# A change to a kernel

A Trainium2 kernel in raw Bass. Each change is traced through the code before it is run; then its result is given, and at the end why.

## The inputs

The reference program's inputs, by name, type and shape:

~~~text
x: float32 [6250, 256]
src: int32 [100000]
dst: int32 [100000]
edge_weight1: float32 [100000, 1]
L0_gnn_mW1: float32 [513, 256]
L0_gnn_mb1: float32 [256]
L0_gnn_ln_g: float32 [256]
L0_gnn_ln_b: float32 [256]
L0_gnn_mW2: float32 [256, 256]
L0_gnn_mb2: float32 [256]
L0_gnn_uW1: float32 [512, 256]
L0_gnn_ub1: float32 [256]
L0_gnn_uW2: float32 [256, 256]
L0_gnn_ub2: float32 [256]
L0_ffn_router_w: float32 [8, 256]
L0_ffn_w1: float32 [8, 256, 256]
L0_ffn_b1: float32 [8, 256]
L0_ffn_w2: float32 [8, 256, 256]
L0_ffn_b2: float32 [8, 256]
~~~

## The kernel

This version passes the check below. Parts that the changes do not touch are left out, as marked.

~~~python
from contextlib import ExitStack
import numpy as np
import concourse.bass as bass
from concourse import mybir
from concourse.alu_op_type import AluOpType as ALU
f32, bf16, i32 = mybir.dt.float32, mybir.dt.bfloat16, mybir.dt.int32
i16 = mybir.dt.int16
ACT = mybir.ActivationFunctionType
AX = mybir.AxisListType
P = 128
N, D, E, X = 6250, 256, 100000, 8
KC = D // P
NB = 125
BK = N // NB
EC = E // NB
CQ = 4
CF = 2 * CQ
GC = 50
NG = EC // GC
SB = 10
NS = GC // SB
GQ = (GC * NB + BK * (CQ - 1)) // CQ
KQ = -(-GQ // P)
LO = CQ * KQ
BX = BK + 1
CT = P // CQ
G = ((E + NG * BK * (CQ - 1)) // CQ + BK * (CT - 1)) // CT
PAIRS = -(-G // 2)
TB = 4
TAILS = -(-PAIRS // TB)
TR = 2 * TB
TP = TAILS
CH = G * CT
SPARE = KQ * P
TABP = -(-G // P)
LD = 11
PADT = 32
PADD = 16 + 2 * LD
MAGIC = float(0x5f3759df)
MSG = 14592
WORK = 17616
EPS = 1e-5
# ... lines 43 to 45 left out
PARTS = [slice(0, 80), slice(80, NB)]
TPARTS = [slice(0, 96), slice(96, TP)]
CB = 2
NC = GC // CB
RI = 4
RG = 4
AC = 10
NP2 = BK // 2
# ... lines 54 to 58 left out
class Step:
    def __init__(self, it, unroll, c):
        self.it, self.unroll, self.c = it, unroll, c
# ... lines 62 to 65 left out
    def of(self, scale=1, add=0):
        const = scale * self.c + add
        return const if isinstance(self.it, int) else self.it * (scale * self.unroll) + const
    def per(self, d, scale=1, add=0):
        const = scale * (self.c // d) + add
        return const if isinstance(self.it, int) else self.it * (scale * self.unroll // d) + const
    def mod(self, k):
        return self.c % k
    def within(self, n):
        return not isinstance(self.it, int) or 0 <= self.c < n
def pipeline(eng, n, depth, unroll, step, enter=None, peel=1):
    first = max(peel, -(-depth // unroll))
    last = (n - 1) // unroll
# ... lines 79 to 93 left out
def wait(eng, sem, value):
    if isinstance(value, int) and value <= 0:
        return
    eng.wait_ge(sem, value)
# ... lines 98 to 101 left out
def gnn_moe_kernel(nc, x, src, dst, edge_w, mW1, mb1, ln_g, ln_b, mW2, mb2, uW1, ub1, uW2, ub2,
                   router_w, w1, b1, w2, b2, out):
    ctx = ExitStack()
    with ctx:
        def sb(name, shape, dt=f32):
            return ctx.enter_context(nc.sbuf_tensor(name, shape, dt))
        def sem(name):
            return ctx.enter_context(nc.semaphore(name))
        ctx.enter_context(nc.allow_non_contiguous_dma(reason="small vectors laid along partitions"))
        recd = nc.dram_tensor("edge_records", (CH + NG * SPARE, CF), f32).ap()
        dstd = nc.dram_tensor("dst_half", (N, D), f32).ap()
        wcd = nc.dram_tensor("edge_weight_column", (3, D), bf16).ap()
        xsd = nc.dram_tensor("routed_tokens", (XT * P, XW), f32).ap()
        yd = nc.dram_tensor("expert_rows", (K2 * N + XD * P, D), f32).ap()
        xtabd = nc.dram_tensor("tile_experts", (P, 1), i32).ap()
# ... lines 117 to 124 stand in the diff
        W2c = sb("W2c", [P, KC, D])
        b2c = sb("b2c", [P, D])
        ub2b = sb("ub2b", [P, D])
        mv1 = sb("mv1", [P, BK, 2])
        ident = sb("ident", [P, P])
# ... lines 130 to 133 left out
        stage = sb("stage", [P, RG, KQ * CF])
        ps = ctx.enter_context(nc.psum_tensor("ps", [P, 8, 512], f32))
        at = [0]
        def cut(floats, shape=None, dt=f32, restart=False, **dims):
            if restart:
                at[0] = 0
            a = work[:, at[0]:at[0] + floats]
            at[0] += floats
            assert at[0] <= WORK
            a = a if dt == f32 else a.bitcast(dt)
            return a.rearrange(shape, **dims) if shape else a
# ... lines 145 to 154 left out
        at[0] = 0
        nch, lc, before, delta, step_of, lcp, fresh = [chunks() for _ in range(7)]
# ... lines 157 to 163 left out
        at[0] = 0
        hi1 = cut(RI * SB * P, "p (r c n) -> p r c n", r=RI, c=SB)
        lov = cut(RI * SB * 2 * LO, "p (r c n f) -> p r c n f", r=RI, c=SB, n=LO)
        assert at[0] == ring_end
        lo1 = cut(2 * SB * LO // 2, "p (r c n) -> p r c n", dt=bf16, r=2, c=SB)
        prod = cut(2 * GC // NS * BK, "p (r c b) -> p r c b", r=2, c=SB)
        val = cut(EC * 2, "p (c f) -> p c f", f=2)
        onesf = cut(P)
        onesh = cut(P // 2, dt=bf16)
# ... lines 173 to 177 left out
        ntile = cut(BK)
        ntilei = cut(BK, dt=i32)
# ... lines 180 to 192 stand in the diff
        at[0] = -(-max(at[0], MSG) // 16) * 16
        tabrow = work[0:1, at[0]:at[0] + PADT + P * TABP].bitcast(i32)
        tabdve = work[0:1, at[0] + PADT + P * TABP:at[0] + PADT + PADD + 2 * P * TABP].bitcast(i32)
        small = [cut(GC, dt=i32) for _ in range(4)]
# ... lines 197 to 217 stand in the diff
        recl = ring[0:TP, 0:2 * TF]
        relt = ring[0:TP, 2 * TF:3 * TF]
        dstt = ring[0:TP, 3 * TF:4 * TF]
# ... lines 221 to 231 left out
        x_in = sem("x_in")
        w_in = sem("w_in")
# ... lines 234 to 238 left out
        rk = sem("vector_chain")
# ... lines 240 to 245 left out
        blk_ready = sem("blk_ready")
        blk_out = sem("blk_out")
        blk_in = sem("blk_in")
        home_ready = sem("chunk_homes")
        rank_ps = sem("positions_summed")
        rank_taken = sem("positions_taken")
        lov_ready = sem("sort_operands")
        sorted_ps = sem("columns_sorted")
        staged = sem("chunks_staged")
        stat_mean = sem("row_means")
        stat_sq = sem("row_spreads")
        scat = [sem(f"scattered{i}") for i in range(RG)]
        scat_done = sem("scat_done")
        recl_in = sem("records_in")
# ... lines 260 to 262 left out
        cols_tr = sem("columns_turned")
        rel_copied = sem("rel_copied")
# ... lines 265 to 287 stand in the diff
                sp.dma_start(srci[e], src.rearrange("(p c) -> p c", p=NB)).then_inc(src_in, 16)
                sp.dma_start(dsti[e], dst.rearrange("(p c) -> p c", p=NB)).then_inc(edges_in, 16)
# ... lines 290 to 297 left out
                for t in range(0, BK, 10):
                    for p in PARTS:
                        sp.dma_start(agg[p, t:t + 10, :], xv[p, t:t + 10, :]).then_inc(x_in, 16)
                for h in range(2):
                    sp.dma_start(W1ab[:, :, h * D:(h + 1) * D],
                                 mW1[h * D:(h + 1) * D, :].rearrange("(k p) n -> p k n", p=P)).then_inc(w_in, 16)
                sp.dma_start(mb1b, mb1.partition_broadcast(P)).then_inc(w_in, 16)
                sp.dma_start(b2c[:, :], mb2.partition_broadcast(P)).then_inc(w_in, 16)
                sp.dma_start(ub2b[:, :], ub2.partition_broadcast(P)).then_inc(w_in, 16)
                sp.dma_start(lng, ln_g.rearrange("(k p) -> p k", p=P)).then_inc(w_in, 16)
                sp.dma_start(lnb, ln_b.rearrange("(k p) -> p k", p=P)).then_inc(w_in, 16)
                sp.dma_start(w1c[0:1], mW1[2 * D:2 * D + 1, :]).then_inc(w_in, 16)
                sp.dma_start(uW1h, uW1[0:D, :].rearrange("(k p) n -> p k n", p=P)).then_inc(u_in, 16)
                sp.wait_ge(wcol_ready, 1)
# ... lines 312 to 353 stand in the diff
            def _(pool):
                nc.gpsimd.memset(rec[:, :, :], 0.0).then_inc(zeros_set, 1)
# ... lines 356 to 358 left out
                nc.gpsimd.memset(ident[:, :], 0.0).then_inc(consts, 1)
                nc.gpsimd.memset(onesh, 1.0).then_inc(consts, 1)
# ... lines 361 to 372 left out
                nc.gpsimd.affine_select(out=ident[:, :], in_=ident[:, :], compare_op=ALU.not_equal, fill=1.0,
                                        base=0, pattern=[[-1, P]], channel_multiplier=1).then_inc(consts, 1)
# ... lines 375 to 380 stand in the diff
                    i = g % RG
                    pool.wait_ge(staged, g + 1)
                    for k in range(KQ):
                        nc.gpsimd.indirect_dma_start(
                            recd, bass.IndirectOffsetOnAxis(ap=home[:, g, k:k + 1], axis=0),
# ... lines 386 to 391 stand in the diff
            @block.vector
            def _(dve):
                done = [0]
                def link(ins):
                    done[0] += 1
                    ins.then_inc(rk, 1)
                    dve.wait_ge(rk, done[0])
# ... lines 399 to 442 left out
                v.tensor_tensor(tt[64:65], lc[64:65, :, 0:BK], step_of[64:65, :, 0:BK], ALU.subtract).then_inc(lc_ready, 1)
# ... lines 444 to 451 left out
                link(v.tensor_tensor_scan(start, onesf[:, 0:BK], ntile, 0.0, ALU.mult, ALU.add))
                link(v.tensor_tensor(start, start, ntile, ALU.subtract))
                ge = cmp.rearrange("p (k b) -> p k b", k=TABP)
# ... lines 455 to 461 stand in the diff
                link(v.tensor_copy(delta[:, :, BK], spare))
                link(v.tensor_copy(step_of[:, :, 0], delta[:, :, 0]))
                link(v.tensor_tensor(step_of[:, :, 1:BX], delta[:, :, 1:BX], delta[:, :, 0:BK], ALU.subtract))
# ... lines 465 to 473 left out
                made = [0]
                def positions(g):
                    dve.wait_ge(rank_ps, g + 1)
                    for s in range(NS + 1):
                        if s < NS:
                            v.tensor_tensor(prod[e, s % 2], one_hot(g)[e, s * SB:(s + 1) * SB, :],
                                            ps[e, s, 0:SB * BK].rearrange("p (c b) -> p c b", c=SB),
                                            ALU.mult).then_inc(rank_taken, 1)
# ... lines 482 to 492 left out
                def operands(g, s):
                    m = g * NS + s
                    r = m % RI
                    wait(dve, sorted_ps, m - RI + 1)
                    wait(dve, lov_ready, m - 1)
                    cols = slice(s * SB, (s + 1) * SB)
                    v.tensor_tensor(lo1[e, m % 2], lof[e, cols].unsqueeze(2).to_broadcast([NB, SB, LO]),
                                    iota_f[e, 0:LO].unsqueeze(1).to_broadcast([NB, SB, LO]), ALU.is_equal).then_inc(rk, 1)
# ... lines 501 to 504 left out
                    done[0] += 1
                    dve.wait_ge(rk, one)
# ... lines 507 to 539 stand in the diff
                                    ALU.mult).then_inc(w2g_ready, 1)
                    v.tensor_scalar(lnbb[:, k], onesf, lnb[:, k:k + 1], None, ALU.mult).then_inc(w2g_ready, 1)
                dve.wait_ge(w2m_ready, 1)
                for k in range(KC):
# ... lines 544 to 551 stand in the diff
                link(v.tensor_scalar(relt.bitcast(i32), packi, 13, None, ALU.arith_shift_right))
                link(v.tensor_scalar(packi, packi, (1 << 13) - 1, None, ALU.bitwise_and))
# ... lines 554 to 562 left out
                link(v.tensor_tensor(wres, wres, rowf[:, 2], ALU.subtract))
                v.tensor_copy(rowf[:, 3], wres).then_inc(rows_ready, 1)
                dve.wait_ge(cols_tr, 2)
# ... lines 566 to 593 stand in the diff
                    act.wait_ge(tt_ps, NG // 2 * (h + 1))
                    nc.scalar.activation(tt[0:NC, NG // 2 * h:NG // 2 * (h + 1), :],
                                         ps[0:NC, 6 + h, 0:NG // 2 * BK].rearrange("p (g b) -> p g b", b=BK),
                                         ACT.Copy).then_inc(tt_ready, 1)
                def mean(t):
                    nc.scalar.activation(ps[e, 7, 0:D], agg[e, t, :], ACT.Copy, scale=-1.0 / D,
                                         accum_out=negm[e, t:t + 1]).then_inc(stat_mean, 1)
                def spread(t):
                    act.wait_ge(stat_mean, t + 1)
# ... lines 603 to 646 stand in the diff
                def position_sums(g):
                    wait(pe, rank_taken, g * NS)
# ... lines 649 to 672 left out
                for h in range(2):
                    pe.wait_ge(tt_ready, h + 1)
# ... lines 675 to 695 stand in the diff
                for k in range(KC):
# ... lines 697 to 702 stand in the diff
                        last = t_.transpose(ps[:, 2 * q + k // 4, k % 4 * TP:(k % 4 + 1) * TP], cols[:, k * P:(k + 1) * P],
# ... lines 704 to 736 stand in the diff
        NEWTON = 3
# ... lines 738 to 752 left out
        tmp = cut(NB8 * 2, "p (r u) -> p r u", r=NB8)
        def messages():
            n_pairs, n_tails = PAIRS, TAILS
            own = []
            def sem(name):
                own.append(nc.alloc_semaphore(name=name))
                return own[-1]
# ... lines 760 to 774 left out
            with nc.Block() as block:
                @block.sync
                def _(sp):
                    def step(m):
                        r = m.mod(RO)
                        wait(sp, pe_steps, m.of(TB, TB - RO * TB))
                        cols = bass.ds(m.of(2 * TB * P), 2 * TB * P)
                        sp.dma_start(ohT[0:NB, r], srcd[0, cols].partition_broadcast(NB)).then_inc(rows_in[r], 16)
                        sp.dma_start(ohT[NB:P, r], wtd[:, cols]).then_inc(rows_in[r], 16)
# ... lines 784 to 795 left out
                    def step(m):
                        if m.within(n_pairs):
                            gather(m)
                    pipeline(pool, n_pairs, 0, RB, step, peel=2)
                @block.vector
                def _(dve):
# ... lines 802 to 807 left out
                    regs = [v.alloc_register(f"block_of_tile{j}") for j in range(16)]
                    offs = [None] * 16
# ... lines 810 to 814 left out
                    def norm(b, k, last):
# ... lines 816 to 823 left out
                        if k == 0:
                            ins = v.scalar_tensor_tensor(out=tmp, in0=ssum[:, now], scalar=1.0 / D ** 2, in1=ssum[:, now],
                                                         op0=ALU.mult, op1=ALU.mult)
                        elif k == 1:
                            ins = v.scalar_tensor_tensor(out=var, in0=ssq[:, now], scalar=1.0 / D, in1=tmp,
                                                         op0=ALU.mult, op1=ALU.subtract)
                        elif k == 2:
                            ins = v.tensor_scalar(var, var, 0.0, EPS, ALU.max, ALU.add)
# ... lines 832 to 839 left out
                        elif t == 1:
                            ins = v.tensor_tensor(tmp, tmp, hvar, ALU.mult)
                        else:
                            ins = v.scalar_tensor_tensor(out=y, in0=tmp, scalar=1.5, in1=y, op0=ALU.add, op1=ALU.mult)
# ... lines 844 to 903 left out
                def _(act):
                    def step(m):
# ... lines 906 to 919 left out
                        if a.within(n_pairs):
                            act.wait_ge(pre_sb, a.of(1, 1))
                            wait(act, nrm, a.per(NB8, LINKS, -LINKS))
# ... lines 923 to 932 left out
                def _(pe):
# ... lines 934 to 944 stand in the diff
                            if m.mod(TB) == 0:
                                pe.wait_ge(ohT_ready, m.per(TB, 1, 1))
                            wait(pe, pre_sb, m.of(1, -1))
                            for u in range(2):
                                o = offs[2 * m.mod(8) + u]
# ... lines 950 to 956 stand in the diff
                            pe.wait_ge(sT_ready, a.of(1, 1))
# ... lines 958 to 980 left out
                    pipeline(pe, n_pairs, LG, 8, step, enter, peel=2)
# ... lines 982 to 988 stand in the diff
            wat[0] += floats
# ... lines 990 to 1015 left out
        cut(0, restart=True)
# ... lines 1017 to 1077 left out
                def step(m):
                    a = m - UA
                    if a.within(NP2):
                        wait(sp, y1b_ready, a.of(1, -1))
                        sp.dma_start(un[a.mod(2)], ud[bass.ds(a.of(), 1)].rearrange("t p k u n -> (t p) k (u n)")).then_inc(un_in[a.mod(2)], 16)
                    s = m.mod(RP)
                    if m.within(NP2):
                        wait(sp, xh_ready, m.of(1, 1 - RP))
                        rows = x[bass.ds(m.of(2 * NB), 2 * NB), :].rearrange("(u p) f -> p u f", p=NB)
                        for p in PARTS:
                            sp.dma_start(xp[s][p], rows[p]).then_inc(xp_in[s], 16)
                        empty_slots(m)
# ... lines 1090 to 1108 left out
                def step(m):
                    a = m - U2
                    if a.within(NP2):
                        pool.wait_ge(var3_ready, a.of(1, 1))
                        nc.gpsimd.tensor_tensor(mv3[n_, bass.ds(a.of(2), 2), 1], var3[a.mod(2)][n_], half3[n_], ALU.pow).then_inc(rstd3_ready, 1)
# ... lines 1114 to 1262 left out
        cut(0, restart=True)
# ... lines 1264 to 1314 left out
                def link(ins):
                    done[0] += 1
                    ins.then_inc(tk, 1)
                    dve.wait_ge(tk, done[0])
# ... lines 1319 to 1379 left out
        RX, RY, RS = 8, 4, 4
        L1, L2H, L2 = 1, 2, 3
        cut(0, restart=True)
# ... lines 1383 to 1389 left out
        hT = cut(2 * 2 * D, "p (r n) -> p r n", r=2)
# ... lines 1391 to 1414 left out
                def step(m):
                    r = m.mod(RX)
                    wait(sp, y_out[m.mod(RY)], m.per(RY, 32, -32))
                    sp.dma_start(xs[:, r], xsd[bass.ds(m.of(2 * P), 2 * P), :].rearrange("(u p) w -> p u w", p=P)).then_inc(xs_in[r], 16)
# ... lines 1419 to 1428 left out
                def step(m):
                    y = m - L2
                    if y.within(XP):
                        r = y.mod(RY)
                        wait_apart(pool, yb_ready, y.of(1, 1), passed_pool)
                        for u in range(2):
                            pool.indirect_dma_start(yd, bass.IndirectOffsetOnAxis(ap=xsr[:, y.mod(RX), u, D:XW], axis=0),
                                                    yb[:, r, u], None).then_inc(y_out[r], 16)
# ... lines 1437 to 1484 left out
                def step(m):
                    if m.within(XP):
                        act.wait_ge(xs_tr, m.of(1, 1))
                        wait(act, h_ps, m.of(1, -1))
                        nc.scalar.activation(xsT[:, m.mod(2)], ps[:, 0, :], ACT.Copy).then_inc(xsT_ready, 1)
                    a = m - L1
                    if a.within(XP):
                        act.wait_ge(hb_ready, a.of(1, 1))
                        wait(act, h_tr, a.of(1, -1))
                        nc.scalar.activation(hg[:, a.mod(2)], hb, ACT.Gelu).then_inc(hg_ready, 1)
                    a = m - L2H
                    if a.within(XP):
                        act.wait_ge(h_tr, a.of(1, 1))
                        wait(act, y_ps, a.of(1, -1))
                        nc.scalar.activation(hT[:, a.mod(2)], ps[:, 2, :], ACT.Copy).then_inc(hT_ready, 1)
# ... lines 1500 to 1554 left out
        cut(0, restart=True)
# ... lines 1556 to 1563 left out
                def step(m):
                    r = m.mod(RF)
                    wait(sp, acc_add, m.of(4, 4 - 4 * RF))
                    rows = yd[bass.ds(m.of(2 * NB * K2), 2 * NB * K2), :]
                    byrow = rows.rearrange("(u p k) n -> p u k n", p=NB, k=K2)
                    for p in PARTS:
                        sp.dma_start(yin[p, r], byrow[p]).then_inc(yin_in[r], 16)
# ... lines 1571 to 1573 left out
                def step(m):
                    r = m.mod(RF)
                    act.wait_ge(acc_add, m.of(4, 4))
                    rows = out[bass.ds(m.of(2 * NB), 2 * NB), :].rearrange("(u p) f -> p u f", p=NB)
                    for p in PARTS:
                        act.dma_start(rows[p], acc[p, r]).then_inc(o_out[r], 16)
# ... lines 1580 to 1585 left out
                def step(m):
                    r = m.mod(RF)
                    dve.wait_ge(yin_in[r], m.per(RF, 32, 32))
                    wait(dve, o_out[r], m.per(RF, 32, 0))
                    for k in range(K2):
                        for u in range(2):
                            t = bass.ds(m.of(2, u), 1)
                            if k:
                                dve.wait_ge(acc_add, m.of(4, u + 1))
                            before = acc[n_, r, u] if k else agg[n_, t, :].rearrange("p t f -> p (t f)")
                            v.scalar_tensor_tensor(out=acc[n_, r, u], in0=yin[n_, r, u, k], scalar=(m1, m2)[k][n_, t],
                                                   in1=before, op0=ALU.mult, op1=ALU.add).then_inc(acc_add, 1)
# ... lines 1598 to 1614 left out
~~~

## The check

Each version is built for the chip and then run in the instruction-level simulator with its race detector on. The run must end, and the outputs must be finite and agree with the reference within bounds. A version can fail by a data race, a semaphore race, a deadlock, NaN or inf, wrong values, a read of memory that it has not written, or a refusal by the build. The simulator fills memory that was never written with NaN and refuses most reads of bytes that still belong to an earlier tile.

## Change 1, to the kernel above

~~~diff
--- before.py
+++ after.py
@@ -117,8 +117,8 @@
         ud = nc.dram_tensor("update_node_half", (NP2, P, KC, 2, NB), f32).ap()
         srcd = nc.dram_tensor("tile_sources", (1, G * P), bf16).ap()
         wtd = nc.dram_tensor("tile_weights", (3, G * P), bf16).ap()
-        tabd = nc.dram_tensor("tile_blocks", (P, TABP), i32).ap()
-        ablk = sb("ablk", [P, 3, BK * D], bf16)
+        tabd = nc.dram_tensor("tile_blocks", (2, P, TABP), i32).ap()
+        ablk = sb("ablk", [P, BK, 3, D], bf16)
         agg = sb("agg", [P, BK, D])
         rec = sb("rec", [P, G, 2])
         work = sb("work", [P, WORK])
@@ -180,13 +180,17 @@
         start = cut(BK)
         gidx = cut(TABP)
         tblk = cut(TABP)
-        tblki = cut(TABP, dt=i32)
+        tblki = cut(2 * TABP, "p (h k) -> p h k", dt=i32, h=2)
         W1ab = cut(KC * 2 * D, "p (k n) -> p k n", k=KC)
         mb1b = cut(D)
+        atmp = mb1b
         lng = cut(KC)
         lnb = cut(KC)
+        late = at[0]
         w1c = cut(D)
         wcp = cut(3 * D // 2, "p (k n) -> p k n", dt=bf16, k=3)
+        uout = work[:, late:late + KC * 2 * NB].rearrange("p (k u n) -> p k u n", k=KC, u=2)
+        mbp = cut(D // 2, dt=bf16)
         uW1h = cut(KC * D, "p (k n) -> p k n", k=KC)
         negm = cut(BK)
         sqs = cut(BK)
@@ -197,21 +201,15 @@
         spot = [cut(GC) for _ in range(3)]
         tt = cut(NG * BK // 2, "p (g b) -> p g b", dt=bf16, g=NG)
         home = cut(NG * KQ, "p (g k) -> p g k", dt=i32, g=NG)
-        ohb = ablk[:, :, :].rearrange("p k n -> p (k n)")
+        ohb = ablk[:, :, :, :].rearrange("p b k n -> p (b k n)")
         ohl = rec[:, :, :].rearrange("p g f -> p (g f)").bitcast(bf16)
         def one_hot(g):
             flat = ohb[:, g * GC * BK:(g + 1) * GC * BK] if g < NG - 1 else ohl[:, 0:GC * BK]
             return flat.rearrange("p (c b) -> p c b", c=GC)
-        vals = val.rearrange("p c f -> p (c f)")
-        hn = [vals[:, 0:D], vals[:, D:2 * D]]
-        bout = [vals[:, 2 * D:3 * D], vals[:, 3 * D:4 * D]]
-        atmp = [vals[:, 4 * D:5 * D], vals[:, 5 * D:6 * D]]
         prods = prod.rearrange("p r c b -> p (r c b)")
-        hnT = [prods[:, 0:KC * NB].rearrange("p (k n) -> p k n", k=KC),
-               prods[:, KC * NB:2 * KC * NB].rearrange("p (k n) -> p k n", k=KC)]
-        uout = [prods[:, (2 + k) * KC * NB:(3 + k) * KC * NB].rearrange("p (f n) -> p f n", f=KC) for k in range(2)]
         tri = prods[:, 0:P]
         los = lo1.rearrange("p r c n -> p (r c n)").bitcast(f32)
+        part = lo1.rearrange("p r c n -> p (r c n)")[:, 0:D]
         lnbb = los[:, 0:KC * P].rearrange("p (k n) -> p k n", k=KC)
         TF = TR * P
         ring = work[:, 0:ring_end]
@@ -265,23 +263,28 @@
         dst_copied = sem("dst_copied")
         var_ready = sem("var_ready")
         std_ready = sem("std_ready")
-        nd = sem("node_chain")
         wcol_ready = sem("wcol_ready")
         wcol_out = sem("wcol_out")
         wcol_in = sem("wcol_in")
         w2g_ready = sem("w2g_ready")
         w2m_ready = sem("w2m_ready")
+        bias_set = sem("bias_set")
+        bias_ready = sem("bias_parts")
+        hn_coef = sem("hn_coefficients")
         hn_ready = sem("hn_ready")
         hn_tr = sem("hn_tr")
         hnT_ready = sem("hnT_ready")
         ab_ready = sem("ab_ready")
-        b_copied = sem("b_copied")
+        b_copied = sem("ab_copied")
+        c2_ready = sem("second_part")
+        c3_ready = sem("third_part")
         a_taken = sem("a_taken")
-        b_stored = [sem("b_stored0"), sem("b_stored1")]
+        b_stored = sem("b_stored")
         u_in = sem("u_in")
         u_ps = sem("u_ps")
         u_copied = sem("u_copied")
-        u_stored = [sem("u_stored0"), sem("u_stored1")]
+        u_stored = sem("u_stored")
+        LATE = BK - NG * NS // 2
         with nc.Block() as block:
             @block.sync
             def _(sp):
@@ -312,42 +315,39 @@
                 sp.dma_start(wcd.rearrange("k n -> (k n)").rearrange("(a n) -> a n", a=1),
                              wcp[0:1].rearrange("p k n -> p (k n)")).then_inc(wcol_out, 16)
                 sp.wait_ge(wcol_out, 16)
-                for k in range(3):
-                    row = wcd[k, :].partition_broadcast(BK).partition_broadcast(P - NB)
-                    sp.dma_start(ablk[NB:P, k, :].rearrange("p (b n) -> p b n", b=BK), row).then_inc(wcol_in, 16)
-                sp.wait_ge(blk_ready, 1)
-                sp.dma_start(tabd, tblki).then_inc(blk_out, 16)
+                row = wcd.rearrange("k n -> (k n)").partition_broadcast(BK).partition_broadcast(P - NB)
+                sp.dma_start(ablk[NB:P, :, :, :].rearrange("p b k n -> p b (k n)"), row).then_inc(wcol_in, 16)
+                sp.wait_ge(blk_ready, 2)
+                sp.dma_start(tabd.rearrange("h p k -> p h k"), tblki).then_inc(blk_out, 16)
+                def stores(t):
+                    sp.wait_ge(b_copied, 2 * (t + 1))
+                    for p in PARTS:
+                        sp.dma_start(dstd[t * NB + p.start:t * NB + p.stop, :], agg[p, t, :]).then_inc(b_stored, 16)
+                    if t % 2:
+                        sp.wait_ge(u_copied, t + 1)
+                        sp.dma_start(ud[t // 2].rearrange("p k u n -> p (k u n)"),
+                                     uout.rearrange("p k u n -> p (k u n)")).then_inc(u_stored, 16)
+                for t in range(BK - LATE):
+                    stores(t)
                 sp.wait_ge(sorted_ps, EC // SB)
                 sp.dma_start(W2raw.rearrange("p (k n) -> p k n", k=KC),
                              mW2.rearrange("(k p) n -> p k n", p=P)).then_inc(w2_in, 16)
+                for t in range(BK - LATE, BK):
+                    stores(t)
                 sp.wait_ge(scat_done, 1)
-                for p in TPARTS:
-                    sp.dma_start(recl[p], recd[0:CH, :].rearrange("(t r) f -> t (r f)", t=TP)[p]).then_inc(recl_in, 16)
                 sp.wait_ge(blk_out, 16)
                 sp.wait_ge(pads_set, 2)
-                tabline = tabd.rearrange("p k -> (p k)").rearrange("(a n) -> a n", a=1)
-                sp.dma_start(tabrow[:, PADT:PADT + P * TABP], tabline).then_inc(blk_in, 16)
-                sp.dma_start(tabdve[:, PADD:PADD + P * TABP], tabline).then_inc(blk_in, 16)
+                tabline = tabd.rearrange("h p k -> h (p k)")
+                sp.dma_start(tabrow[:, PADT:PADT + P * TABP], tabline[0:1]).then_inc(blk_in, 16)
+                sp.dma_start(tabdve[:, PADD:PADD + P * TABP], tabline[1:2]).then_inc(blk_in, 16)
                 for k in range(4):
                     sp.wait_ge(rows_ready, k + 1)
                     line = srcd if k == 0 else wtd[k - 1:k, :]
                     for p in TPARTS:
                         sp.dma_start(line.rearrange("a (t n) -> (a t) n", t=TP)[p], rowf[p, k]).then_inc(rows_out, 16)
-                def step(m):
-                    sp.wait_ge(b_copied, m.of(1, 1))
-                    for p in PARTS:
-                        sp.dma_start(dstd[bass.ds(m.of(NB, p.start), p.stop - p.start), :],
-                                     bout[m.mod(2)][p]).then_inc(b_stored[m.mod(2)], 16)
-                    sp.wait_ge(u_copied, m.of(1, 1))
-                    sp.dma_start(ud[bass.ds(m.per(2), 1), :, :, m.mod(2), :].rearrange("t p f n -> (t p) f n"),
-                                 uout[m.mod(2)]).then_inc(u_stored[m.mod(2)], 16)
-                with sp.Fori(0, BK // 2) as it:
-                    for c in range(2):
-                        step(Step(it, 2, c))
-                for h in range(2):
-                    sp.wait_ge(b_stored[h], 32 * (BK // 2))
-                    sp.wait_ge(u_stored[h], 16 * (BK // 2))
-                sp.wait_ge(wcol_in, 48)
+                sp.wait_ge(b_stored, 32 * BK)
+                sp.wait_ge(u_stored, 16 * NP2)
+                sp.wait_ge(wcol_in, 16)
                 sp.wait_ge(blk_in, 32)
                 sp.wait_ge(rows_out, 128)
             @block.gpsimd
@@ -375,6 +375,26 @@
                 nc.gpsimd.affine_select(out=tri, in_=onesf, compare_op=ALU.is_gt, fill=0.0,
                                         base=0, pattern=[[1, P]], channel_multiplier=-1).then_inc(consts, 1)
                 nc.gpsimd.memset(pick[:, NC - 1:NC], 1.0).then_inc(consts, 1)
+                made = [0]
+                def after(ins):
+                    made[0] += 1
+                    ins.then_inc(bias_set, 1)
+                    pool.wait_ge(bias_set, made[0])
+                pool.wait_ge(w_in, 16 * 8)
+                o, h = slice(0, 1), slice(0, 65)
+                after(nc.gpsimd.tensor_copy(wcp[o, 0], w1c[o]))
+                after(nc.gpsimd.tensor_tensor(w1c[o], w1c[o], wcp[o, 0], ALU.subtract))
+                after(nc.gpsimd.tensor_copy(wcp[o, 1], w1c[o]))
+                after(nc.gpsimd.tensor_tensor(w1c[o], w1c[o], wcp[o, 1], ALU.subtract))
+                nc.gpsimd.tensor_copy(wcp[o, 2], w1c[o]).then_inc(wcol_ready, 1)
+                after(nc.gpsimd.memset(mbp[h], 0.0))
+                for k in range(3):
+                    row = slice(32 * k, 32 * k + 1)
+                    after(nc.gpsimd.tensor_copy(part[h], mb1b[h]))
+                    nc.gpsimd.tensor_copy(mbp[row], part[row]).then_inc(bias_ready, 1)
+                    pool.wait_ge(bias_ready, k + 1)
+                    if k < 2:
+                        after(nc.gpsimd.tensor_tensor(mb1b[h], mb1b[h], part[h], ALU.subtract))
                 pool.wait_ge(home_ready, 1)
                 pool.wait_ge(zeros_out, 64)
                 for g in range(NG):
@@ -386,6 +406,8 @@
                             stage[:, i, k * CF:(k + 1) * CF], None).then_inc(scat[i], 16)
                 for i in range(RG):
                     pool.wait_ge(scat[i], 16 * KQ * (NG // RG))
+                for p in TPARTS:
+                    nc.gpsimd.dma_start(recl[p], recd[0:CH, :].rearrange("(t r) f -> t (r f)", t=TP)[p]).then_inc(recl_in, 16)
                 pool.sem_inc(scat_done, 1)
                 nc.gpsimd.memset(tabrow[:, 0:PADT], 0).then_inc(pads_set, 1)
                 nc.gpsimd.memset(tabdve[:, 0:PADD], 0).then_inc(pads_set, 1)
@@ -455,7 +477,8 @@
                 link(v.tensor_tensor(ge, start.unsqueeze(1).to_broadcast([P, TABP, BK]),
                                      gidx.unsqueeze(2).to_broadcast([P, TABP, BK]), ALU.is_le))
                 link(v.tensor_reduce(out=tblk, in_=ge, axis=AX.X, op=ALU.add))
-                v.tensor_scalar(tblki, tblk, -1.0, float(D), ALU.add, ALU.mult).then_inc(blk_ready, 1)
+                v.tensor_scalar(tblki[:, 0], tblk, -1.0, float(3 * D), ALU.add, ALU.mult).then_inc(blk_ready, 1)
+                v.tensor_scalar(tblki[:, 1], tblk, -1.0, float(D), ALU.add, ALU.mult).then_inc(blk_ready, 1)
                 link(v.tensor_tensor(delta, before, lc, ALU.subtract))
                 link(v.tensor_scalar(start, start, float(CT), None, ALU.mult))
                 link(v.tensor_tensor(delta[:, :, 0:BK], delta[:, :, 0:BK], start.unsqueeze(1).to_broadcast([P, NG, BK]), ALU.add))
@@ -507,33 +530,47 @@
                     v.tensor_tensor(lov[e, r], lo1[e, m % 2].unsqueeze(3).to_broadcast([NB, SB, LO, 2]),
                                     val[e, g * GC + s * SB:g * GC + (s + 1) * SB, :].unsqueeze(2).to_broadcast([NB, SB, LO, 2]),
                                     ALU.mult).then_inc(lov_ready, 1)
-                dve.wait_ge(w_in, 16 * 8)
-                o = slice(0, 1)
-                link(v.tensor_copy(wcp[o, 0], w1c[o]))
-                link(v.tensor_tensor(w1c[o], w1c[o], wcp[o, 0], ALU.subtract))
-                link(v.tensor_copy(wcp[o, 1], w1c[o]))
-                link(v.tensor_tensor(w1c[o], w1c[o], wcp[o, 1], ALU.subtract))
-                v.tensor_copy(wcp[o, 2], w1c[o]).then_inc(wcol_ready, 1)
+                def second(t):
+                    dve.wait_ge(b_copied, 2 * (t + 1))
+                    wait(dve, c3_ready, t)
+                    v.tensor_tensor(atmp[e], ps[e, 6, 0:D], ablk[e, t, 0], ALU.subtract).then_inc(a_taken, 1)
+                def third(t):
+                    dve.wait_ge(c2_ready, t + 1)
+                    v.tensor_tensor(ablk[e, t, 2], atmp[e], ablk[e, t, 1], ALU.subtract).then_inc(c3_ready, 1)
+                def node_parts(m):
+                    if m % 2 == 1 and m >= 3:
+                        second((m - 3) // 2)
+                    if m % 2 == 0 and m >= 4:
+                        third((m - 4) // 2)
+                dve.wait_ge(bias_ready, 3)
+                dve.wait_ge(stat_sq, BK)
+                link(v.tensor_scalar(mv1[e, :, 0], negm[e], -1.0, None, ALU.mult))
+                link(v.tensor_scalar(mv1[e, :, 1], sqs[e], 1.0 / D, None, ALU.mult))
+                v.tensor_scalar(mv1[e, :, 1], mv1[e, :, 1], EPS, None, ALU.add).then_inc(var_ready, 1)
                 positions(0)
+                dve.wait_ge(std_ready, 1)
+                link(v.reciprocal(mv1[e, :, 1], mv1[e, :, 1]))
+                v.tensor_tensor(sqs[e], negm[e], mv1[e, :, 1], ALU.mult).then_inc(hn_coef, 1)
                 split_a()
                 split_b()
                 for g in range(NG):
                     for s in range(NS - 2):
                         operands(g, s)
+                        node_parts(g * NS + s)
                     if g + 1 < NG:
                         positions(g + 1)
                     operands(g, NS - 2)
+                    node_parts(g * NS + NS - 2)
                     if g + 1 < NG:
                         split_a()
                     operands(g, NS - 1)
+                    node_parts(g * NS + NS - 1)
                     if g + 1 < NG:
                         dve.wait_ge(lov_ready, (g + 1) * NS)
                         split_b()
-                dve.wait_ge(x_in, 160)
-                dve.wait_ge(stat_sq, BK)
-                link(v.tensor_scalar(mv1[e, :, 0], negm[e], -1.0, None, ALU.mult))
-                link(v.tensor_scalar(mv1[e, :, 1], sqs[e], 1.0 / D, None, ALU.mult))
-                v.tensor_scalar(mv1[e, :, 1], mv1[e, :, 1], EPS, None, ALU.add).then_inc(var_ready, 1)
+                for t in range(BK - LATE - 1, BK - 5):
+                    third(t - 1)
+                    second(t)
                 dve.wait_ge(w2_in, 16)
                 for k in range(KC):
                     v.tensor_scalar(W2g[:, k], W2raw[:, k * D:(k + 1) * D], lng[:, k:k + 1], None,
@@ -544,8 +581,10 @@
                     v.scalar_tensor_tensor(out=W2c[:, k], in0=ps[:, 0, 0:D], scalar=-1.0 / D, in1=W2g[:, k],
                                            op0=ALU.mult, op1=ALU.add)
                 link(v.tensor_tensor(b2c[:, :], b2c[:, :], ps[:, 1, 0:D], ALU.add))
-                dve.wait_ge(std_ready, 1)
-                link(v.reciprocal(mv1[e, :, 1], mv1[e, :, 1]))
+                for t in range(BK - 5, BK):
+                    third(t - 1)
+                    second(t)
+                third(BK - 1)
                 dve.wait_ge(recl_in, 32)
                 pairs = recl.rearrange("p (n f) -> p n f", f=2)
                 link(v.tensor_copy(packi, pairs[:, :, 0]))
@@ -566,28 +605,6 @@
                 for h in range(2):
                     v.tensor_copy(rec[:, :, 1].bitcast(i32).rearrange("p (t k) -> p k t", k=TR)[:, 4 * h:4 * h + 4, :],
                                   ps[:, 2 + h, 0:4 * TP].rearrange("p (k t) -> p k t", k=4)).then_inc(dst_copied, 1)
-                def step(m):
-                    if m.within(BK):
-                        s = m.mod(2)
-                        wait(dve, hn_tr, m.of(1, -1))
-                        t = bass.ds(m.of(), 1)
-                        v.tensor_scalar(hn[s][e], agg[e, t, :].rearrange("p t f -> p (t f)"),
-                                        mv1[e, t, 0], mv1[e, t, 1], ALU.subtract, ALU.mult).then_inc(hn_ready, 1)
-                    a = m - 2
-                    if a.within(BK):
-                        s = a.mod(2)
-                        dve.wait_ge(ab_ready, a.of(1, 1))
-                        t = bass.ds(a.of(D), D)
-                        tmp = atmp[s][e]
-                        v.tensor_tensor(tmp, ps[e, 2 + s, 0:D], mb1b[e], ALU.add).then_inc(a_taken, 1)
-                        dve.wait_ge(a_taken, a.of(1, 1))
-                        for k in range(2):
-                            v.tensor_copy(ablk[e, k, t], tmp).then_inc(nd, 1)
-                            dve.wait_ge(nd, a.of(5, 2 * k + 1))
-                            v.tensor_tensor(tmp, tmp, ablk[e, k, t], ALU.subtract).then_inc(nd, 1)
-                            dve.wait_ge(nd, a.of(5, 2 * k + 2))
-                        v.tensor_copy(ablk[e, 2, t], tmp).then_inc(nd, 1)
-                pipeline(dve, BK, 2, 2, step)
             @block.scalar
             def _(act):
                 for h in range(2):
@@ -603,44 +620,68 @@
                     wait(act, stat_sq, t)
                     nc.scalar.activation(ps[e, 7, D:2 * D], agg[e, t, :], ACT.Square, bias=negm[e, t:t + 1],
                                          accum_out=sqs[e, t:t + 1]).then_inc(stat_sq, 1)
+                def normal(t):
+                    nc.scalar.activation(agg[e, t, :], agg[e, t, :], ACT.Identity, bias=sqs[e, t:t + 1],
+                                         scale=mv1[e, t, 1:2]).then_inc(hn_ready, 1)
+                def turned(t):
+                    act.wait_ge(hn_tr, t + 1)
+                    nc.scalar.activation(agg[:, t, 0:KC * NB], ps[:, 7, 0:KC * NB], ACT.Copy).then_inc(hnT_ready, 1)
+                def update_half(t):
+                    act.wait_ge(u_ps, t + 1)
+                    if t % 2 == 0:
+                        wait(act, u_stored, 16 * (t // 2))
+                    nc.scalar.activation(uout[:, :, t % 2, :], ps[:, 7, D:D + KC * NB].rearrange("p (f n) -> p f n", f=KC),
+                                         ACT.Copy).then_inc(u_copied, 1)
+                def halves(t):
+                    act.wait_ge(ab_ready, t + 1)
+                    act.wait_ge(rank_taken, NS * (min((3 * D * (t + 1) - 1) // (GC * BK), NG - 2) + 1))
+                    nc.scalar.activation(ablk[e, t, 0], ps[e, 6, 0:D], ACT.Copy).then_inc(b_copied, 1)
+                    nc.scalar.activation(agg[e, t, :], ps[e, 6, D:2 * D], ACT.Copy).then_inc(b_copied, 1)
+                def second(t):
+                    act.wait_ge(a_taken, t + 1)
+                    nc.scalar.activation(ablk[e, t, 1], atmp[e], ACT.Copy).then_inc(c2_ready, 1)
                 act.wait_ge(tt_ready, 2)
                 act.wait_ge(x_in, 160)
                 mean(0)
-                for g in range(NG):
-                    for t in range(BK * g // NG, BK * (g + 1) // NG):
-                        act.wait_ge(stat_mean, t + 1)
-                        wait(act, stat_sq, t)
-                        if t + 1 < BK:
-                            mean(t + 1)
-                        spread(t)
-                    act.wait_ge(sorted_ps, (g + 1) * NS)
-                    wait(act, scat[g % RG], 16 * KQ * (g // RG))
-                    nc.scalar.activation(stage[:, g % RG, :], ps[:, 5 + g % 2, 0:2 * LO], ACT.Copy).then_inc(staged, 1)
+                for t in range(BK):
+                    act.wait_ge(stat_mean, t + 1)
+                    wait(act, stat_sq, t)
+                    if t + 1 < BK:
+                        mean(t + 1)
+                    spread(t)
                 act.wait_ge(var_ready, 1)
                 nc.scalar.activation(mv1[0:NB, :, 1], mv1[0:NB, :, 1], ACT.Sqrt).then_inc(std_ready, 1)
+                act.wait_ge(wcol_out, 16)
+                act.wait_ge(bias_ready, 3)
+                act.wait_ge(hn_coef, 1)
+                normal(0)
+                for m in range(NG * NS):
+                    if m % NS == NS - 1:
+                        g = m // NS
+                        act.wait_ge(sorted_ps, m + 1)
+                        wait(act, scat[g % RG], 16 * KQ * (g // RG))
+                        nc.scalar.activation(stage[:, g % RG, :], ps[:, 5, 0:2 * LO], ACT.Copy).then_inc(staged, 1)
+                    t = m // 2
+                    if m % 2 == 0:
+                        turned(t)
+                        if t > 0:
+                            second(t - 1)
+                    else:
+                        normal(t + 1)
+                        update_half(t)
+                        halves(t)
+                for t in range(BK - LATE, BK):
+                    turned(t)
+                    second(t - 1)
+                    if t + 1 < BK:
+                        normal(t + 1)
+                    update_half(t)
+                    halves(t)
+                second(BK - 1)
                 act.wait_ge(cols_tr, 1)
                 for h in range(2):
                     nc.scalar.activation(rec[:, :, 0].rearrange("p (t k) -> p k t", k=TR)[:, 4 * h:4 * h + 4, :],
                                          ps[:, h, 0:4 * TP].rearrange("p (k t) -> p k t", k=4), ACT.Copy).then_inc(rel_copied, 1)
-                def step(m):
-                    s = m.mod(2)
-                    if m.within(BK):
-                        act.wait_ge(hn_tr, m.of(1, 1))
-                        wait(act, ab_ready, m.of(1, -1))
-                        wait(act, u_ps, m.of(1, -1))
-                        nc.scalar.activation(hnT[s], ps[:, 4 + s, 0:KC * NB].rearrange("p (k n) -> p k n", k=KC),
-                                             ACT.Copy).then_inc(hnT_ready, 1)
-                    b = m - 2
-                    if b.within(BK):
-                        act.wait_ge(u_ps, b.of(1, 1))
-                        wait(act, u_stored[b.mod(2)], b.per(2, 16, 0))
-                        nc.scalar.activation(uout[b.mod(2)], ps[:, 6 + b.mod(2), 0:KC * NB].rearrange("p (f n) -> p f n", f=KC),
-                                             ACT.Copy).then_inc(u_copied, 1)
-                        act.wait_ge(a_taken, b.of(1, 1))
-                        wait(act, b_stored[b.mod(2)], b.per(2, 32, 0))
-                        nc.scalar.activation(bout[b.mod(2)][0:NB], ps[0:NB, 2 + b.mod(2), D:2 * D],
-                                             ACT.Copy).then_inc(b_copied, 1)
-                pipeline(act, BK, 2, 2, step, peel=2)
             @block.tensor
             def _(pe):
                 t_ = nc.tensor
@@ -675,21 +716,51 @@
                     t_.matmul(ps[:, h, 0:NG // 2 * BK], onesh[0:NC, :],
                               tt[0:NC, NG // 2 * h:NG // 2 * (h + 1), :].rearrange("p g b -> p (g b)"),
                               start=True, stop=True).then_inc(cnt_ps, 1)
+                def turn(t):
+                    pe.wait_ge(hn_ready, t + 1)
+                    wait(pe, u_copied, t)
+                    for k in range(KC):
+                        last = t_.transpose(ps[:, 7, k * NB:(k + 1) * NB], agg[e, t, k * P:(k + 1) * P], ident[e, e])
+                    last.then_inc(hn_tr, 1)
+                def products(t):
+                    hT = agg[:, t, 0:KC * NB].rearrange("p (k n) -> p k n", k=KC)
+                    pe.wait_ge(hnT_ready, t + 1)
+                    for f in range(KC):
+                        for k in range(KC):
+                            last = t_.matmul(ps[:, 7, D + f * NB:D + (f + 1) * NB], uW1h[:, k, f * P:(f + 1) * P], hT[:, k, :],
+                                             start=(k == 0), stop=(k == KC - 1))
+                    last.then_inc(u_ps, 1)
+                    wait(pe, a_taken, t)
+                    wait(pe, b_copied, 2 * t)
+                    for k in range(KC):
+                        t_.matmul(ps[e, 6, :], hT[:, k, :], W1ab[:, k, :], start=(k == 0), stop=False)
+                    t_.matmul(ps[e, 6, 0:D], onesh[0:65, e], mbp[0:65], start=False, stop=True).then_inc(ab_ready, 1)
                 pe.wait_ge(tri_ready, 4)
                 pe.wait_ge(lc_ready, 2)
                 position_sums(0)
+                pe.wait_ge(u_in, 16)
+                pe.wait_ge(w_in, 16 * 8)
+                pe.wait_ge(bias_ready, 3)
                 for g in range(NG):
                     if g + 1 < NG:
                         position_sums(g + 1)
-                    wait(pe, staged, g - 1)
+                    wait(pe, staged, g)
                     for s in range(NS):
-                        pe.wait_ge(lov_ready, g * NS + s + 1)
-                        r = (g * NS + s) % RI
+                        m = g * NS + s
+                        pe.wait_ge(lov_ready, m + 1)
+                        r = m % RI
                         for c in range(SB):
-                            last = t_.matmul(ps[:, 5 + g % 2, 0:2 * LO], hi1[e, r, c, :],
+                            last = t_.matmul(ps[:, 5, 0:2 * LO], hi1[e, r, c, :],
                                              lov[e, r, c].rearrange("p n f -> p (n f)"),
                                              start=(s + c == 0), stop=(s * SB + c == GC - 1))
                         last.then_inc(sorted_ps, 1)
+                        if m % 2 == 0:
+                            turn(m // 2)
+                        else:
+                            products(m // 2)
+                for t in range(BK - LATE, BK - 5):
+                    turn(t)
+                    products(t)
                 pe.wait_ge(w2g_ready, 2 * KC)
                 for k in range(KC):
                     nc.tensor.matmul(ps[:, 0, 0:D], onesf, W2g[:, k], start=(k == 0), stop=(k == KC - 1))
@@ -697,6 +768,9 @@
                     last = nc.tensor.matmul(ps[:, 1, 0:D], lnbb[:, k], W2raw[:, k * D:(k + 1) * D],
                                             start=(k == 0), stop=(k == KC - 1))
                 last.then_inc(w2m_ready, 1)
+                for t in range(BK - 5, BK):
+                    turn(t)
+                    products(t)
                 pe.wait_ge(cols_ready, 1)
                 for q, cols in enumerate((relt, dstt)):
                     for k in range(TR):
@@ -704,33 +778,6 @@
                                             ident[0:TP, 0:TP])
                     last.then_inc(cols_tr, 1)
                 pe.wait_ge(dst_copied, 2)
-                def step(m):
-                    if m.within(BK):
-                        s = m.mod(2)
-                        pe.wait_ge(hn_ready, m.of(1, 1))
-                        wait(pe, hnT_ready, m.of(1, -1))
-                        for k in range(KC):
-                            last = nc.tensor.transpose(ps[:, 4 + s, k * NB:(k + 1) * NB],
-                                                       hn[s][0:NB, k * P:(k + 1) * P], ident[0:NB, 0:NB])
-                        last.then_inc(hn_tr, 1)
-                    a = m - 1
-                    if a.within(BK):
-                        s = a.mod(2)
-                        pe.wait_ge(hnT_ready, a.of(1, 1))
-                        wait(pe, a_taken, a.of(1, -1))
-                        wait(pe, b_copied, a.of(1, -1))
-                        for k in range(KC):
-                            last = nc.tensor.matmul(ps[0:NB, 2 + s, :], hnT[s][:, k, :], W1ab[:, k, :],
-                                                    start=(k == 0), stop=(k == KC - 1))
-                        last.then_inc(ab_ready, 1)
-                        wait(pe, u_copied, a.of(1, -1))
-                        for f in range(KC):
-                            for k in range(KC):
-                                last = nc.tensor.matmul(ps[:, 6 + s, f * NB:(f + 1) * NB], uW1h[:, k, f * P:(f + 1) * P],
-                                                        hnT[s][:, k, :], start=(k == 0), stop=(k == KC - 1))
-                        last.then_inc(u_ps, 1)
-                pe.wait_ge(u_in, 16)
-                pipeline(pe, BK, 1, 2, step)
         RE, RB, RS, RT, RO, RQ = 4, 8, 8, 4, 2, 8
         LP, LS, LX, LC, LM, LZ, LG = 1, 2, 4, 5, 8, 9, 10
         NB8 = 4
@@ -934,11 +981,12 @@
                     t_ = nc.tensor
                     regs = [t_.alloc_register(f"block_of_tile{j}") for j in range(16)]
                     offs = [None] * 16
+                    ablkf = ablk[:, :, :, :].rearrange("p b k n -> p (b k n)")
                     def enter(it):
                         if isinstance(it, int) and 8 * it >= n_pairs:
                             return
                         t_.load(regs, tabrow[0:1, bass.ds(it * 16 + PADT, 16)])
-                        offs[:] = [t_.snap(r, min_val=0, max_val=(BK - 1) * D) for r in regs]
+                        offs[:] = [t_.snap(r, min_val=0, max_val=(BK - 1) * 3 * D) for r in regs]
                     def step(m):
                         if m.within(n_pairs):
                             s = m.mod(2)
@@ -950,7 +998,7 @@
                                 c = (2 * m.mod(TB) + u) * P
                                 for k in range(3):
                                     last = t_.matmul(ps[:, 1 + s, u * D:(u + 1) * D], ohT[:, m.mod(8) // TB, c:c + P],
-                                                     ablk[:, k, bass.ds(o, D)], start=(k == 0), stop=(k == 2))
+                                                     ablkf[:, bass.ds(o + k * D, D)], start=(k == 0), stop=(k == 2))
                         a = m - LM
                         if a.within(n_pairs):
                             s = a.mod(2)
@@ -982,7 +1030,7 @@
             nc.clear_and_free_semaphores(own)
             nc.all_engine_barrier()
         messages()
-        wts = ablk[:, :, :].rearrange("p k n -> p (k n)").bitcast(f32)
+        wts = ablk[:, :, :, :].rearrange("p b k n -> p (b k n)").bitcast(f32)
         wat = [0]
         def wcut(floats, shape=None, **dims):
             a = wts[:, wat[0]:wat[0] + floats]
~~~

### Trace

1. Hunks in order.
   - `tabd` gains a leading 2; `ablk` becomes [P, BK, 3, D].
   - `tblki` gets two halves; `atmp` aliases `mb1b`; `uout` lies over `w1c`/`wcp`; `mbp` is new.
   - `ohb` is re-viewed; `hn`, `bout`, `hnT` go; `part` lies in `lo1`.
   - Semaphores are swapped; `LATE` = 50 - 40 = 10.
   - SP: one wcol DMA, unrolled `stores`, two table rows, `recl` load removed.
   - Pool: bf16 splits of `w1c` and `mb1b`; `recl` load.
   - DVE: scaled tables, early statistics, `second`/`third` among `operands`; old step removed.
   - ACT: statistics first, then `normal`, `turned`, `update_half`, `halves`, `second`.
   - PE: `turn`/`products` among the sort; sort only in bank 5, node work in 6 and 7.
   - Messages: `ablkf` indexing; `wts` view.

2. Table and `ablk`. G = 848, so TABP = 7 and a line is 896 ints. `tabd.rearrange("h p k -> p h k")` matches `tblki`, and `blk_ready` 2 covers both halves. PE gets multiples of 768: the last slice ends at 49*768 + 512 + 256 = 38400, the row size. DVE still gets multiples of 256 from row 1. `w1c` parts reach rows 125 to 127 as [3, 50, 768], which fits `p b (k n)`. This closes.

3. Does `ablk[e, t]` overwrite one-hot data still needed? A group takes 2500 bf16; groups 0 to 14 end at 37500. Block t ends at 768(t+1). `halves` waits `NS * (min((3 * D * (t + 1) - 1) // (GC * BK), NG - 2) + 1)`: t=0 gives 5, t=3 gives 10, t=39 gives 65, t=49 gives 75. `rank_taken` follows `rank_ps`, so PE has read those groups too. Parts 1 and 2 come after `b_copied` of the same t. Closed by that wait. The code that creates the one-hots is left out; the wcol DMA names only rows NB:P while `positions` reads rows `e`.

4. Pool's splits. `w_in` 128 is all eight DMAs (two W1ab, mb1b, b2c, ub2b, lng, lnb, w1c). Each of these Pool operations whose result a later Pool operation reads goes through `after`, so a core difference cannot expose stale data. `mbp[h]` is zeroed over 65 rows, then rows 0, 32 and 64 get the three residual parts. `part` is rewritten only after `bias_ready` k+1. DVE waits `bias_ready` 3 before `operands` writes `lo1` or `second` writes `mb1b`. DVE lost its own `w_in` wait, yet `lng`, `lnb` and `b2c` are ordered through `bias_ready`. Closed.

5. `uout` takes 500 floats over `w1c` (256) and `wcp` (384). ACT waits `wcol_out` 16 before any `update_half`, so the DMA out of `wcp` has ended. For t=2 it waits `u_stored` 16, for t=48 it waits 384; there is one store per pair, after `u_copied` t+1 at odd t. Total 16*25 = `16 * NP2`. Closed.

6. Normalization. DVE waits `stat_sq` 50, forms variance and gives `var_ready`; ACT's Sqrt gives `std_ready`; DVE links the reciprocal and writes `sqs = negm * rstd` with `hn_coef`. ACT computes `agg*rstd - mean*rstd` in place. All statistics readers of `agg` precede it through that chain.

7. In-place `agg[t]`. `normal` writes rows e, PE transposes after `hn_ready`, `turned` writes 128 x 250 after `hn_tr`, `products` reads after `hnT_ready`, and `halves` overwrites after `ab_ready`, by which time both product sets have completed in PE order. The DMA waits `b_copied` 2(t+1), thus the second copy. Does a later phase need x in `agg`? The update phase reloads x into `xp`; the message lines that use `agg` are left out, so nothing printed contradicts it.

8. Bank 7. `turn(t)` waits `u_copied` t; `turned` reads after `hn_tr`; `products` writes only after `hnT_ready`; `update_half` reads after `u_ps`. PE and ACT therefore alternate. The means and squares in that bank finish before `hn_coef`. The flag `start=(k == 0)` at f=1 clears bits in the bank, but f=0 is already complete, and the Trainium skill's PSUM page says only bits are cleared, not data.

9. Bank 6. PE waits `a_taken` t and `b_copied` 2t. ACT makes both copies; DVE reads after `b_copied` 2(t+1). No two engines overlap. The bias matmul `onesh[0:65, e]` by `mbp[0:65]` has K=65, M=125, N=256 and adds onto columns whose bits are set. The matmuls that write columns D:2D all carry `stop=False`; per the Trainium skill's PSUM page `last_mm` has no observable effect on hardware, and ACT reads after `ab_ready`. This closes on values.

10. Bank 5. PE waits `staged` g before group g, and ACT stages group g after `sorted_ps` 5(g+1). The open sum there is untouched by starts in other banks.

11. `atmp`. `second(t)` waits `c3_ready` t; `third(t)` waits `c2_ready` t+1, given after ACT's read. m=3 gives second(0), m=4 third(0), m=5 second(1); m=79 gives second(38). The tail begins third(38), second(39), and ends third(49). Indices are complete.

12. Can the engines block each other? At m=2t ACT waits DVE's second(t-1), met at DVE m=2t+1; that operand step needs only `sorted_ps` 2t-2, already reached since PE has turned t at m=2t. Its second needs halves(t-1), ACT's m=2t-1. PE at m=2t+1 needs `lov_ready` 2t+2, signalled before that second. At a group boundary, m=5: PE waits `staged` 1; ACT stages at m=4 before `turned(2)`, after halves(1), which needs products(1) at PE m=3. `position_sums(2)` needs `rank_taken` 10, given by DVE in group 0. At the end, m=79 stages group 15 before its node work. No cycle.

13. Tail. PE runs t=40..44, then W2, then 45..49; DVE runs second(39)..second(44), W2, then 45..49. `w2_in` comes from SP after stores(39) and `sorted_ps` 80, both reachable. SP waits `scat_done` only after all stores; `recl_in` moved to Pool, so DVE's wait does not depend on SP there. Pool issues `recl` after every `scat`, hence after `sorted_ps` 80, so the ring's sort operands are dead and the records have landed.

14. Space. The work cuts grow by 7 + 128 floats. The printed part reaches about 15434 floats before rounding, and the two table rows need 1862 more, against 17616; lines 173 to 177 are left out, so the total cannot be formed.

15. No fault is established. The riskiest access is the in-place rewrite of `agg[t]` as transposed input and then as the stored half; `hn_tr`, `hnT_ready`, `ab_ready` and `b_copied` order each reuse. The forecast is a pass, with remaining doubt over unseen cuts and the unseen uses of `agg`.

Verdict before the run: it passes the check (chance of passing: 77 in 100).

### Result

The version passed the check. It also gave the right result on a Trainium2 chip.

## Why change 1 passed

A near version failed with a data race:

~~~text
RaceCondition: Single-core race (core 0)
WRITE(work) without proper synchronization with prior op READ(work) which is Pool instruction #28, but this WRITE is only synchronized with Pool instructions through #20.
Prior Instruction I-343 :  PL TensorCopy wait:S[bias_set]>=6 out=[dt.bfloat16@work_set+29750:[[35232, 1], [1, 256]]] in=[dt.bfloat16@work_set+18560:[[35232, 1], [1, 256]]]  update:S[bias_parts]++1
[cut]
~~~

From that version to this one:

~~~diff
--- before.py
+++ after.py
@@ -533,4 +533,5 @@
                 def second(t):
                     dve.wait_ge(b_copied, 2 * (t + 1))
+                    wait(dve, c3_ready, t)
                     v.tensor_tensor(atmp[e], ps[e, 6, 0:D], ablk[e, t, 0], ALU.subtract).then_inc(a_taken, 1)
                 def third(t):
@@ -539,8 +540,8 @@
                 def node_parts(m):
                     if m % 2 == 1 and m >= 3:
-                        t = (m - 3) // 2
-                        if t > 0:
-                            third(t - 1)
-                        second(t)
+                        second((m - 3) // 2)
+                    if m % 2 == 0 and m >= 4:
+                        third((m - 4) // 2)
+                dve.wait_ge(bias_ready, 3)
                 dve.wait_ge(stat_sq, BK)
                 link(v.tensor_scalar(mv1[e, :, 0], negm[e], -1.0, None, ALU.mult))
@@ -732,8 +733,7 @@
                     wait(pe, a_taken, t)
                     wait(pe, b_copied, 2 * t)
-                    t_.matmul(ps[e, 6, 0:D], onesh[0:65, e], mbp[0:65], start=True, stop=False)
                     for k in range(KC):
-                        last = t_.matmul(ps[e, 6, :], hT[:, k, :], W1ab[:, k, :], start=False, stop=(k == KC - 1))
-                    last.then_inc(ab_ready, 1)
+                        t_.matmul(ps[e, 6, :], hT[:, k, :], W1ab[:, k, :], start=(k == 0), stop=False)
+                    t_.matmul(ps[e, 6, 0:D], onesh[0:65, e], mbp[0:65], start=False, stop=True).then_inc(ab_ready, 1)
                 pe.wait_ge(tri_ready, 4)
                 pe.wait_ge(lc_ready, 2)
~~~

The riskiest new reuse is `part`, which lies in the bytes of `lo1`. Pool fills `part[h]` and copies it into `mbp[row]` for k = 0, 1, 2, while DVE's `operands` writes `lo1[e, m % 2]`. In the first calls nothing in that write's own waits covers Pool: the wait on `sorted_ps` is skipped until m = 4, and `lov_ready` counts DVE's own writes. The line that closes it is `dve.wait_ge(bias_ready, 3)`, ahead of every `operands` call: the third increment comes from the last copy out of `part`.

The near version lacks that line. Its message names I-343, a Pool TensorCopy that waits `bias_set` >= 6 and increments `bias_parts`. Six is four weight steps, the memset and the first fill, so this is the k = 0 copy. Its input offset, 18560 bf16 elements, is 9280 floats: 5120 for `hi1` plus 4160 for `lov`, where `lo1` begins. The message does not name the writer; likely it is `operands` on `lo1`. The rule, from the message, is that a write must be synchronized with an earlier read of its bytes on another engine; the Bass rules require waits for cross-engine dependencies.

The other edits, to the order of `third` and `second` and to the bias matmul, are not tied to this message.

The trace in hindsight. The forecast was right. Step 4 decided it: it names `bias_ready` 3 as the wait before `operands` writes `lo1`, exactly the line the near version lacks. Step 15 ranked the reuse of `agg[t]` as riskier; the near run points to `part` instead, though that ranking is a judgement. Steps 3, 7 and 14 rested on left-out lines: creation of the one-hots, later uses of `agg`, and the cuts between `onesh` and `ntile`. The pass settles these for this build and simulated run; the chip run, with the right result, agrees. Offset 29750 in the message puts `mbp` at float 14875, against 14694 from printed cuts, so 181 floats are unseen before it.

To carry over. When scratch for a job moved to another engine is laid over a buffer that a later loop writes, check that the loop's engine waits for the last read of the scratch, since its own ring waits need not cover that engine.
